# A change to a kernel

A Trainium2 kernel in Tile for eight cores. Each change is traced through the code before it is run; then its result is given, and at the end why.

## The inputs

From the reference program:

~~~python
kernel_name = 'mk_seq_preln_d1_jaxref_r4_6215c9'
~~~

The reference program's inputs, by name, type and shape, before any split over the cores:

~~~text
L0_attn_x: bfloat16 [8, 1024, 256]
L0_attn_in_proj_w: bfloat16 [1024, 256]
L0_attn_conv_w: bfloat16 [512, 512, 4]
L0_attn_conv_b: bfloat16 [512]
L0_attn_dt_w: bfloat16 [512, 512]
L0_attn_dt_b: bfloat16 [512]
L0_attn_A_log: bfloat16 [512, 16]
L0_attn_D: bfloat16 [512]
L0_attn_B_w: bfloat16 [16, 512]
L0_attn_C_w: bfloat16 [16, 512]
L0_attn_out_w: bfloat16 [256, 512]
L0_ffn_gate_w: bfloat16 [8, 256]
L0_ffn_w_gate: bfloat16 [8, 256, 352]
L0_ffn_w_up: bfloat16 [8, 256, 352]
L0_ffn_w_down: bfloat16 [8, 352, 256]
L0_ffn_sw_gate: bfloat16 [256, 352]
L0_ffn_sw_up: bfloat16 [256, 352]
L0_ffn_sw_down: bfloat16 [352, 256]
L0_ffn_shared_gate_w: bfloat16 [1, 256]
~~~

## The kernel

This version passes the check below.

~~~python
from contextlib import ExitStack, nullcontext
from concourse import mybir
from concourse.masks import make_identity
OP = mybir.AluOpType
ACT = mybir.ActivationFunctionType
BF = mybir.dt.bfloat16
F32 = mybir.dt.float32
C8 = ("core_a", "core_b", "hbm")
GROUPS = [list(range(8))]
T, DM, DI, NS = 1024, 256, 512, 16
YS = 4
MANUAL = {mybir.EngineType.Activation, mybir.EngineType.DVE, mybir.EngineType.PE}
SIZES = (384, 384, 256)
STARTS = (0, 384, 768)
NCH = len(SIZES)
LM = max(SIZES)
E, I = 8, 352
ITS = [(0, 128), (128, 128), (256, 96)]
EPS_A, EPS_B = 1.078125, 9.275972843170166e-07
EXPM5 = 0.006737946999085467
def input_shard_spec():
    return {"L0_attn_x": (C8, None, None), "L0_attn_conv_w": (C8, None, None)}
def kernel(tc, ins, outs):
    nc = tc.nc
    V, S, G, PE, SP = nc.vector, nc.scalar, nc.gpsimd, nc.tensor, nc.sync
    g = {k.split("_", 1)[1]: v for k, v in ins.items()}
    x_d = g["attn_x"]
    with ExitStack() as st:
        const = st.enter_context(tc.sbuf_pool(name="const", bufs=1))
        chk = st.enter_context(tc.sbuf_pool(name="chk", bufs=2))
        ring = st.enter_context(tc.sbuf_pool(name="ring", bufs=4))
        wk = st.enter_context(tc.sbuf_pool(name="wk", bufs=2))
        sm = st.enter_context(tc.sbuf_pool(name="sm", bufs=2))
        ident = const.tile([128, 128], BF, name="ident")
        make_identity(nc, ident[:])
        load_cm = tc.sbuf_pool(name="load", bufs=1)
        load = load_cm.__enter__()
        ps0_cm = tc.psum_pool(name="ps0", bufs=8)
        ps0 = ps0_cm.__enter__()
        def pst(shape, dt=F32):
            return ps0.tile(list(shape), dt, name="ps0_t", tag="ps0_t")
        cw = load.tile([64, DI * 4], BF, name="cw")
        SP.dma_start(out=cw[:], in_=g["attn_conv_w"][:, :, :].rearrange("o i k -> o (i k)"))
        ipx = load.tile([128, 4, DM], BF, name="ipx")
        SP.dma_start(out=ipx[:], in_=g["attn_in_proj_w"][0:DI, :].rearrange("(a p) c -> p a c", p=128))
        xs = const.tile([128, 8, DM], BF, name="xs")
        SP.dma_start(out=xs[:], in_=x_d[0, :, :].rearrange("(a p) c -> p a c", p=128))
        ipz = load.tile([128, 4, DM], BF, name="ipz")
        SP.dma_start(out=ipz[:], in_=g["attn_in_proj_w"][DI:2 * DI, :].rearrange("(a p) c -> p a c", p=128))
        dtw = load.tile([128, 4, DI], BF, name="dtw")
        SP.dma_start(out=dtw[:], in_=g["attn_dt_w"][:, :].rearrange("(a p) i -> p a i", p=128))
        bcw = load.tile([32, DI], BF, name="bcw")
        SP.dma_start(out=bcw[0:16, :], in_=g["attn_B_w"][:, :])
        SP.dma_start(out=bcw[16:32, :], in_=g["attn_C_w"][:, :])
        alog = load.tile([128, 4, NS], BF, name="alog")
        SP.dma_start(out=alog[:], in_=g["attn_A_log"][:, :].rearrange("(a p) n -> p a n", p=128))
        small = load.tile([128, 3, 4], BF, name="small")
        with nc.allow_non_contiguous_dma("per-channel vectors"):
            for k, nm in enumerate(("attn_conv_b", "attn_dt_b", "attn_D")):
                SP.dma_start(out=small[:, k, :], in_=g[nm][:].rearrange("(a p) -> p a", p=128))
        ow = const.tile([128, 2, DI], BF, name="ow")
        SP.dma_start(out=ow[:], in_=g["attn_out_w"][:, :].rearrange("(a p) i -> p a i", p=128))
        gw = const.tile([9, DM], BF, name="gw")
        SP.dma_start(out=gw[0:8, :], in_=g["ffn_gate_w"][:, :])
        SP.dma_start(out=gw[8:9, :], in_=g["ffn_shared_gate_w"][:, :])
        last_act, manual, last_pow = [None], [False], [None]
        def act(*args, **kw):
            if manual[0]:
                S.activation(*args, **kw)
                return
            with tc.issue_after(last_act[0]) if last_act[0] is not None else nullcontext():
                i = S.activation(*args, **kw)
            last_act[0] = i.ins if hasattr(i, "ins") else i
        mhalf = const.tile([128, 8], F32, name="mhalf")
        V.memset(mhalf[:], -0.5)
        pre = load.tile([128, 1], F32, name="pre")
        act(pre[:], mhalf[:, 0:1], ACT.Silu)
        zer = const.tile([1, 128], BF, name="zer")
        V.memset(zer[:], 0.0)
        NBM = LM // 64
        duT = [const.tile([128, NBM, 128], BF, name=f"duT{i}") for i in range(6)]
        Bd = [const.tile([128, NBM, NS, 64], BF, name=f"Bd{i}") for i in range(2)]
        for t_ in duT:
            V.memset(t_[64:128, :, :], 0.0)
        eps = const.tile([1, 2, 384], BF, name="eps")
        V.memset(eps[:, 0, :], EPS_A)
        V.memset(eps[:, 1, :], EPS_B)
        xnT = const.tile([128, 2, 3 + T], BF, name="xnT")
        V.memset(xnT[:, :, 0:3], 0.0)
        hl = const.tile([128, 4, NS], BF, name="hl")
        zs = const.tile([128, 4, T], BF, name="zs")
        def bd_pad(i, after):
            with tc.issue_after(after):
                G.memset(Bd[i][64:128, :, :, :], 0.0)
            SP.dma_start(out=Bd[i][64:65, :, :, :].rearrange("p a b c -> p (a b c)").rearrange("p (x y) -> p x y", y=384),
                        in_=eps[:, 1, :].unsqueeze(1).to_broadcast([1, 16, 384]))
        for i in range(6):
            SP.dma_start(out=duT[i][64:65, :, :].rearrange("p a c -> p (a c)").rearrange("p (x y) -> p x y", y=384),
                        in_=eps[:, 0, :].unsqueeze(1).to_broadcast([1, 2, 384]))
        def ln_stats(mv, src):
            stt = sm.tile([128, 6], F32, name="stt")
            V.bn_stats(stt[:], src)
            V.bn_aggr(mv, stt[:])
        def ln_rstd(mv, n):
            rs = sm.tile([128, n], F32, name="rs", padded_shape=[128, 8])
            ve = sm.tile([128, n], F32, name="ve", padded_shape=[128, 8])
            V.tensor_scalar(ve[:], mv[:, 0:n, 1], 1e-5, None, OP.add)
            pw_i = G.tensor_tensor(rs[:], ve[:], mhalf[:, 0:n], OP.pow)
            last_pow[0] = pw_i.ins if hasattr(pw_i, "ins") else pw_i
            return rs
        smf = const.tile([128, 3, 4], F32, name="smf")
        wcv = const.tile([128, 8, DI], BF, name="wcv")
        bcT = const.tile([128, 4, 32], BF, name="bcT")
        dtT = const.tile([128, 4, DI], BF, name="dtT")
        def conv(c, o, u, ps_):
            for _ in conv_steps(c, o, u, ps_, 8, now):
                pass
        def now(lag, fn):
            fn()
        def conv_steps(c, o, u, ps_, per, later):
            t0, L = STARTS[c], SIZES[c]
            pu = ps_((128, L))
            for n in range(8):
                k, cc_ = n // 2, n % 2
                PE.matmul(pu[:], lhsT=wcv[:, cc_ * 4 + k, o * 128:(o + 1) * 128], rhs=xnT[:, cc_, t0 + k:t0 + k + L],
                          start=(n == 0), stop=(n == 7))
                if n % per == per - 1 and n < 7:
                    yield
            later(1, lambda: S.activation(u[:, o, :], pu[:], ACT.Identity, bias=smf[:, 0, o:o + 1]))
            yield
        def new_u(c):
            return chk.tile([128, 4, SIZES[c]], BF, name=f"u{c}", bufs=1)
        man = tc.manual_schedule(engines=MANUAL)
        man.__enter__()
        manual[0] = True
        warm = pst((128, 128))
        for _ in range(28):
            PE.matmul(warm[:], lhsT=ident[:], rhs=ident[:], start=True, stop=True)
        mv1 = const.tile([128, 8, 2], F32, name="mv1")
        rs1 = []
        def stats(lo, hi):
            for tt in range(lo, hi):
                stt = sm.tile([128, 6], F32, name="stt")
                V.bn_stats(stt[:], xs[:, tt, :])
                V.bn_aggr(mv1[:, tt, :], stt[:])
            rs1.append(ln_rstd(mv1[:, lo:hi, :], hi - lo))
        xns = {}
        def normed(tt):
            xns[tt] = wk.tile([128, DM], BF, name="xn", bufs=3)
            V.tensor_scalar(xns[tt][:], xs[:, tt, :], mv1[:, tt, 0:1], rs1[tt // 4][:, tt % 4:tt % 4 + 1], OP.subtract, OP.mult)
        def to_xnT(tt):
            pt = pst((128, 2, 128), BF)
            for cc_ in range(2):
                PE.transpose(pt[:, cc_, :], xns[tt][:, cc_ * 128:(cc_ + 1) * 128], ident[:])
            S.copy(xnT[:, :, tt * 128 + 3:tt * 128 + 131], pt[:])
        stats(0, 4)
        stats(4, 8)
        cwT = load.tile([128, 4, 4, 64], BF, name="cwT")
        for k in range(4):
            p0 = pst((128, 4, 64), BF)
            for ib in range(4):
                PE.transpose(p0[:, ib, :], cw[:].rearrange("o (i k) -> o i k", k=4)[:, ib * 128:(ib + 1) * 128, k], ident[0:64, 0:64])
            S.copy(cwT[:, k, :, :], p0[:])
        mine = load.tile([128, 8, 64], BF, name="mine")
        for c in range(2):
            p1 = pst((128, 4, 64))
            for k in range(4):
                for ib in range(4):
                    PE.matmul(p1[:, k, :], lhsT=ipx[:, ib, c * 128:(c + 1) * 128], rhs=cwT[:, k, ib, :],
                              start=(ib == 0), stop=(ib == 3))
            S.copy(mine[:, c * 4:c * 4 + 4, :], p1[:])
        wcr = wcv[:].rearrange("p k (r o) -> p k r o", o=64)
        with tc.collective(replica_groups=GROUPS, shared_outs=[wcr], sems=1) as cc:
            (recv,) = cc.sems
            n_ = cc.remote_dma_broadcast_einops(wcr, mine[:], remote_sem=recv, repeat="R p k o -> S p k R o")
            cc.wait_inc(recv, n_, acquire=[wcr])
        bd_pad(0, last_pow[0])
        for tt in range(4):
            normed(tt)
        zT = const.tile([128, 2, DI], BF, name="zT")
        for c in range(2):
            p4 = pst((128, DI), BF)
            for a in range(4):
                PE.transpose(p4[:, a * 128:(a + 1) * 128], ipz[:, a, c * 128:(c + 1) * 128], ident[:])
            V.tensor_copy(zT[:, c, :], p4[:])
        for tt in range(4):
            to_xnT(tt)
        for tt in range(4, 8):
            normed(tt)
        for tt in range(4, 8):
            to_xnT(tt)
        def zproj(lo, n, o, al, cp):
            pz = al((128, n))
            for cc_ in range(2):
                PE.matmul(pz[:], lhsT=zT[:, cc_, o * 128:(o + 1) * 128], rhs=xnT[:, cc_, 3 + lo:3 + lo + n],
                          start=(cc_ == 0), stop=(cc_ == 1))
            cp(1, lambda: S.activation(zs[:, o, lo:lo + n], pz[:], ACT.Silu))
        for o in range(4):
            zproj(0, SIZES[0], o, pst, now)
        for ib in range(4):
            p2 = pst((128, DI), BF)
            for a in range(4):
                PE.transpose(p2[:, a * 128:(a + 1) * 128], dtw[:, a, ib * 128:(ib + 1) * 128], ident[:])
            V.tensor_copy(dtT[:, ib, :], p2[:])
        p5 = pst((128, 4, 32), BF)
        for ib in range(4):
            PE.transpose(p5[:, ib, :], bcw[:, ib * 128:(ib + 1) * 128], ident[0:32, 0:32])
        V.tensor_copy(bcT[:], p5[:])
        V.tensor_copy(smf[:], small[:])
        hdtb = const.tile([128, 4], F32, name="hdtb")
        V.tensor_scalar(hdtb[:], smf[:, 1, :], 0.5, None, OP.mult)
        An = const.tile([128, 4, NS], F32, name="An")
        act(An[:], alog[:], ACT.Exp)
        mx = load.tile([128, 1], F32, name="mx")
        V.tensor_reduce(mx[:], An[:].rearrange("p a n -> p (a n)"), mybir.AxisListType.X, OP.max)
        big = load.tile([128, 2], BF, name="big")
        V.memset(big[:, 1:2], 1.0)
        V.tensor_scalar(big[:, 0:1], mx[:], 5.0, None, OP.is_gt)
        V.tensor_scalar(An[:], An[:], -0.5, None, OP.mult)
        u0 = new_u(0)
        conv(0, 0, u0, pst)
        conv(0, 1, u0, pst)
        pf = pst((1, 1))
        PE.matmul(pf[:], lhsT=big[:, 0:1], rhs=big[:, 1:2], start=True, stop=True)
        flag = const.tile([1, 1], mybir.dt.int32, name="flag")
        V.tensor_scalar(flag[:], pf[:], 0.5, None, OP.is_gt)
        clip_on = nc.values_load(flag[0:1, 0:1], engines=(mybir.EngineType.DVE,), min_val=0, max_val=1)
        dD = const.tile([128, 4, 128], BF, name="dD")
        for a in range(4):
            V.tensor_scalar(dD[:, a, :], ident[:], smf[:, 2, a:a + 1], None, OP.mult)
        conv(0, 2, u0, pst)
        conv(0, 3, u0, pst)
        owT = const.tile([128, 4, DM], BF, name="owT")
        gT = const.tile([128, 2, 9], BF, name="gT")
        ps0_cm.__exit__(None, None, None)
        psw = st.enter_context(tc.psum_pool(name="psw", bufs=3, reuse_waits="tile"))
        psb = st.enter_context(tc.psum_pool(name="psb", bufs=2, reuse_waits="tile"))
        psy = st.enter_context(tc.psum_pool(name="psy", bufs=1, reuse_waits="tile"))
        pso = st.enter_context(tc.psum_pool(name="pso", bufs=1, reuse_waits="tile"))
        c_d = nc.dram_tensor("c_scr", [NCH, 16, LM], BF)
        w_d = nc.dram_tensor("w_scr", [NCH, 9, LM], BF)
        def ps(shape, dt=F32):
            return psw.tile(list(shape), dt, name="psm_t", tag="psm_t", bufs=2)
        def psa(shape, dt=F32):
            return psw.tile(list(shape), dt, name="psa_t", tag="psa_t", bufs=1)
        class Steps:
            def __init__(self):
                self.t, self.q = 0, []
            def later(self, lag, fn):
                self.q.append((self.t + lag, fn))
            def tick(self):
                self.t += 1
                due = [f for w, f in self.q if w <= self.t]
                self.q = [(w, f) for w, f in self.q if w > self.t]
                for f in due:
                    f()
        chunks = [dict(Cb={}, dt={}) for _ in range(NCH)]
        def load_c(c, q):
            L = SIZES[c]
            t = chk.tile([128, 4, L], BF, name=f"cb{q}", bufs=1, padded_shape=[128, 4, LM])
            SP.dma_start(out=t[:], in_=c_d[c, q * 4:q * 4 + 4, 0:L].unsqueeze(0).to_broadcast([128, 4, L]))
            chunks[c]["Cb"][q] = t
        def mk_bd(c, n0, nn, eng):
            NB = SIZES[c] // 64
            btk = chunks[c]["btk"]
            eng.tensor_tensor(Bd[c % 2][0:64, 0:NB, n0:n0 + nn, :],
                              btk[:, :, n0:n0 + nn].unsqueeze(3).to_broadcast([64, NB, nn, 64]),
                              ident[0:64, 0:64].unsqueeze(1).unsqueeze(1).to_broadcast([64, NB, nn, 64]), OP.mult)
        def mk_dt(c, o, later, lag=1):
            d, L = chunks[c], SIZES[c]
            NB = L // 64
            u = d["u"]
            pd = psa((128, L))
            for k in range(4):
                PE.matmul(pd[:], lhsT=dtT[:, k, o * 128:(o + 1) * 128], rhs=u[:, k, :], start=(k == 0), stop=(k == 3))
            def tanh():
                th = wk.tile([128, L], F32, name="th", padded_shape=[128, LM])
                S.activation(th[:], pd[:], ACT.Tanh, bias=hdtb[:, o:o + 1], scale=0.5)
                def mul():
                    dt = chk.tile([128, L], F32, name="dt", bufs=5, padded_shape=[128, LM])
                    d["dt"][o] = dt
                    V.tensor_scalar(dt[:], th[:], 2e-4 - 1.0, 1.0, OP.max, OP.add)
                    du = wk.tile([128, L], BF, name="du", padded_shape=[128, LM])
                    V.scalar_tensor_tensor(du[:], dt[:], 2.0, u[:, o, :], OP.min, OP.mult)
                    def tr():
                        pt = psa((64, NB, 128), BF)
                        for tb in range(NB):
                            PE.transpose(pt[:, tb, :], du[:, tb * 64:(tb + 1) * 64], ident[:])
                        if c == 0 and o == 0:
                            V.tensor_copy(duT[0][0:64, 0:NB, :], pt[:])
                        else:
                            later(lag, lambda: S.copy(duT[(c * 4 + o) % 6][0:64, 0:NB, :], pt[:]))
                    if c == 0 and o == 0:
                        d["tr0"] = tr
                    else:
                        later(lag, tr)
                later(2 * lag, mul)
            later(lag, tanh)
        def mk_b(c, later, al=None):
            d, L = chunks[c], SIZES[c]
            NB, u = L // 64, d["u"]
            pbt = (al or psa)((64, NB, NS))
            for tb in range(NB):
                for k in range(4):
                    PE.matmul(pbt[:, tb, :], lhsT=u[:, k, tb * 64:(tb + 1) * 64], rhs=bcT[:, k, 0:16], start=(k == 0), stop=(k == 3))
            def ev():
                d["btk"] = wk.tile([64, NB, NS], BF, name="btk", padded_shape=[64, NBM, NS])
                V.tensor_scalar(d["btk"][:], pbt[:], 0.5, None, OP.mult)
            later(1, ev)
        def mk_c(c, later, al=None):
            d, L = chunks[c], SIZES[c]
            pb = (al or psa)((16, L))
            for k in range(4):
                PE.matmul(pb[:], lhsT=bcT[:, k, 16:32], rhs=d["u"][:, k, :], start=(k == 0), stop=(k == 3))
            def ev():
                bcs = wk.tile([16, L], BF, name="bcs", padded_shape=[16, LM])
                S.copy(bcs[:], pb[:])
                SP.dma_start(out=c_d[c, :, 0:L], in_=bcs[:])
            later(1, ev)
        def phase_conv(c, per):
            chunks[c]["u"] = new_u(c)
            for o in range(4):
                yield from conv_steps(c, o, chunks[c]["u"], ps, per, later)
                yield
        def phase_dt(c, gap):
            mk_b(c, later)
            yield
            yield
            mk_c(c, later)
            yield
            yield
            for i in range(max(16, 3 * gap + 1)):
                if i < 16:
                    mk_bd(c, i, 1, G)
                if i % gap == 0 and i // gap < 4:
                    mk_dt(c, i // gap, later)
                yield
        def first():
            for o in range(1, 4):
                mk_dt(0, o, later)
                for _ in range(5):
                    yield
                if o == 1:
                    bd_pad(1, last_pow[0])
            for _ in range(18):
                yield
            for ib in range(0, 4, 2):
                p4 = ps((128, 2, 2, 128), BF)
                for i in range(2):
                    for a in range(2):
                        PE.transpose(p4[:, i, a, :], ow[:, a, (ib + i) * 128:(ib + i + 1) * 128], ident[:])
                later(2, lambda p4=p4, ib=ib: V.tensor_copy(owT[:, ib:ib + 2, :], p4[:].rearrange("p i a b -> p i (a b)")))
                yield
                yield
            p6 = ps((128, 2, 16), BF)
            for c in range(2):
                PE.transpose(p6[:, c, 0:9], gw[:, c * 128:(c + 1) * 128], ident[0:9, 0:9])
            later(2, lambda: V.tensor_copy(gT[:], p6[:, :, 0:9]))
            for _ in range(16):
                yield
            burst[0] = True
            for o in range(4):
                for lo in (SIZES[0], SIZES[0] + (T - SIZES[0]) // 2):
                    zproj(lo, (T - SIZES[0]) // 2, o, ps, later)
                    yield
            burst[0] = False
        a_t, py_t, burst, n_exp, bcp = {}, {}, [False], [0], []
        def exp_one():
            c, i = divmod(n_exp[0], 64)
            if c >= NCH:
                return
            o, n = divmod(i, 16)
            L = SIZES[c]
            k = n_exp[0] // 8
            if i % 8 == 0:
                a_t[k] = ring.tile([128, 8, L], BF, name="a", bufs=4, padded_shape=[128, 8, LM])
            act(a_t[k][:, n % 8, :], chunks[c]["dt"][o][:], ACT.Exp, scale=An[:, o, n:n + 1])
            n_exp[0] += 1
        def exp_ok():
            c, i = divmod(n_exp[0], 64)
            return c < NCH and i // 16 in chunks[c]["dt"]
        h_t, pb_t = {}, {}
        def emit_b(gi):
            c, i = divmod(gi, 64)
            if c >= NCH:
                return
            o, n = divmod(i, 16)
            L = SIZES[c]
            with tc.high_priority(offset=400):
                pb = psb.tile([128, L], F32, name="pb", padded_shape=[128, 512])
                for tb in range(L // 64):
                    PE.matmul(pb[:, tb * 64:(tb + 1) * 64], lhsT=duT[(c * 4 + o) % 6][:, tb, :], rhs=Bd[c % 2][:, tb, n, :],
                              start=True, stop=True)
            pb_t[gi] = pb
        def scan_one(c, i):
            o, n = divmod(i, 16)
            q = n // 4
            L = SIZES[c]
            if n % 4 == 0:
                h_t[c, o, q] = ring.tile([128, 4, L], BF, name="h", bufs=7, padded_shape=[128, 4, LM])
            h = h_t[c, o, q]
            a = a_t[c * 8 + i // 8]
            if i % 8 == 0:
                with tc.If(clip_on != 0):
                    V.tensor_scalar(a[:], a[:], EXPM5, None, OP.max)
            V.tensor_tensor_scan(h[:, n % 4, :], a[:, n % 8, :], pb_t.pop(c * 64 + i)[:],
                                 0.0 if c == 0 else hl[:, o, n:n + 1], op0=OP.mult, op1=OP.add)
            if n % 4 == 3:
                late = o == 3 and q >= 2
                if c < NCH - 1:
                    (V if late else G).tensor_copy(hl[:, o, q * 4:q * 4 + 4], h[:, :, L - 1])
                (V if late else G).tensor_tensor(h[:], h[:], chunks[c]["Cb"][q][:], OP.mult)
        def y_mm(c, o, n):
            d = chunks[c]
            L = SIZES[c]
            h = h_t[c, o, n // 4]
            if n == 0:
                py_t[0] = psy.tile([128, L], F32, name="py", padded_shape=[128, 512])
                PE.matmul(py_t[0][:], lhsT=dD[:, o, :], rhs=d["u"][:, o, :], start=True, stop=False)
            py = py_t[0]
            PE.matmul(py[:], lhsT=ident[:], rhs=h[:, n % 4, :], start=False, stop=(n == 15))
            if n == 15:
                if o == 0:
                    d["yg"] = chk.tile([128, 4, L], BF, name="yg", bufs=1, padded_shape=[128, 4, LM])
                later(2, lambda: V.tensor_tensor(d["yg"][:, o, :], py[:], zs[:, o, STARTS[c]:STARTS[c] + L], OP.mult))
        y_at = {}
        for c in range(NCH):
            for o in range(4):
                for n in range(16):
                    e = o * 16 + n // 4 * 4 + 3
                    lag = (4, 3, 3)[c]
                    w = 16 * o + 4 * lag + max(n, 3 + n // 2)
                    if o == 3:
                        w = (66, 62, 61)[c] + n // 4
                    y_at.setdefault(c * 64 + w, []).append((c, o, n))
        main = Steps()
        later = main.later
        def scan(c, gens):
            for i in range(64):
                gi = c * 64 + i
                main.tick()
                for s0, g_ in gens:
                    if i >= s0:
                        next(g_, None)
                for key in y_at.pop(gi, ()):
                    y_mm(*key)
                cnt = 0
                while not burst[0] and exp_ok() and cnt < (2 if n_exp[0] - gi < (10 if gi < 32 else 22) else 1) and n_exp[0] < 8 * (gi // 8 + 4):
                    exp_one()
                    cnt += 1
                scan_one(c, i)
                if c == 0 or (8, 7)[c - 1] < i < (23, 20)[c - 1]:
                    pd = pso.tile([128, 4, DM], F32, name="pos")
                    N_ = 256 if c == 0 else 512
                    PE.matmul(pd[:].rearrange("p a b -> p (a b)")[:, 0:N_], lhsT=ident[:], rhs=wcv[:, 0, 0:N_], start=True, stop=True)
                emit_b(gi + 2)
                if c + 1 < NCH and i >= 48 and i % 4 == 3:
                    load_c(c + 1, (i - 48) // 4)
            for _, g_ in gens:
                for _ in g_:
                    main.tick()
        def keep_warm(k):
            t = pso.tile([128, 4, DM], F32, name="pos")
            for _ in range(k):
                PE.matmul(t[:, 0:2, :], lhsT=ident[:], rhs=wcv[:, 0, :].rearrange("p (a b) -> p a b", a=2), start=True, stop=True)
        pre_o = {}
        def early_oproj(c):
            for tt in range(SIZES[c] // 128):
                pre_o[tt] = (psa, ps)[tt % 2]((128, DM))
                for k in range(3):
                    PE.matmul(pre_o[tt][:], lhsT=chunks[c]["yg"][:, k, tt * 128:(tt + 1) * 128], rhs=owT[:, k, :],
                              start=(k == 0), stop=False)
        def moe(c):
            d = chunks[c]
            L = SIZES[c]
            TT, T0 = L // 128, STARTS[c] // 128
            last = c == NCH - 1
            bc = bcp[0]
            def go(n=1):
                for _ in range(n):
                    yield
            x1 = bc.tile([128, TT, DM], F32, name="x1", padded_shape=[128, LM // 128, DM])
            x2T = bc.tile([128, 2, L], BF, name="x2T", padded_shape=[128, 2, LM])
            wT = bc.tile([9, L], BF, name="wT", padded_shape=[9, LM])
            mv = sm.tile([128, 8, 2], F32, name="mv")
            for tt in range(TT):
                def oproj(tt=tt):
                    po = pre_o[tt] if last else ps((128, DM))
                    for k in range(3 if last else 0, 4):
                        PE.matmul(po[:], lhsT=d["yg"][:, k, tt * 128:(tt + 1) * 128], rhs=owT[:, k, :],
                                  start=(k == 0), stop=(k == 3))
                    later(1, lambda: V.tensor_tensor(x1[:, tt, :], po[:], xs[:, T0 + tt, :], OP.add))
                    later(2, lambda: ln_stats(mv[:, tt, :], x1[:, tt, :]))
                oproj()
                if not last:
                    yield from go()
            if last:
                keep_warm(8)
            yield from go()
            yield from go()
            rs = ln_rstd(mv, TT)
            yield from go(4)
            for tt in range(TT):
                def norm(tt=tt):
                    x2 = wk.tile([128, DM], BF, name="xn", bufs=3)
                    V.tensor_scalar(x2[:], x1[:, tt, :], mv[:, tt, 0:1], rs[:, tt:tt + 1], OP.subtract, OP.mult)
                    def tr():
                        pt = ps((128, 2, 128), BF)
                        for cc_ in range(2):
                            PE.transpose(pt[:, cc_, :], x2[:, cc_ * 128:(cc_ + 1) * 128], ident[:])
                        later(1, lambda: S.copy(x2T[:, :, tt * 128:(tt + 1) * 128], pt[:]))
                    later(1, tr)
                norm()
                yield from go()
            sl, wts, xes = {}, {}, {}
            def psbt(shape):
                return psb.tile(list(shape), F32, name="pb", padded_shape=[128, 512])
            def weights(e):
                if e >= 9:
                    return
                if last and e >= 3:
                    big_ = ring.tile([128, 8, LM], BF, name="a", bufs=4)
                    flat = big_[:].rearrange("p a b -> p (a b)")
                    wg = flat[:, 0:2 * I].rearrange("p (a b) -> p a b", a=2)
                    wu = flat[:, 2 * I:4 * I].rearrange("p (a b) -> p a b", a=2)
                    hw = ring.tile([128, 4, LM], BF, name="h", bufs=7)
                    wd = hw[:].rearrange("p a b -> p (a b)")[:, 0:3 * DM].rearrange("p (a b) -> p a b", a=3)
                else:
                    wg = bc.tile([128, 2, I], BF, name="wg", bufs=3)[:]
                    wu = bc.tile([128, 2, I], BF, name="wu", bufs=4)[:]
                    wd = bc.tile([128, 3, DM], BF, name="wd", bufs=3)[:]
                sg_, su_, sd_ = ((g["ffn_w_gate"][e, :, :], g["ffn_w_up"][e, :, :], g["ffn_w_down"][e, :, :]) if e < 8 else
                                 (g["ffn_sw_gate"][:, :], g["ffn_sw_up"][:, :], g["ffn_sw_down"][:, :]))
                SP.dma_start(out=wg, in_=sg_.rearrange("(c p) i -> p c i", p=128))
                SP.dma_start(out=wu, in_=su_.rearrange("(c p) i -> p c i", p=128))
                SP.dma_start(out=wd[:, 0:2, :], in_=sd_[0:256, :].rearrange("(k p) h -> p k h", p=128))
                SP.dma_start(out=wd[0:96, 2, :], in_=sd_[256:352, :])
                wts[e] = (wg, wu, wd)
            def gate(e, it, lag=1, al=None):
                o, sz = ITS[it]
                if it == 0:
                    weights(e)
                pg = (al or (psa if c and it == 0 else ps))((128, L))
                for cc_ in range(2):
                    PE.matmul(pg[0:sz, :], lhsT=wts[e][0][:, cc_, o:o + sz], rhs=x2T[:, cc_, :], start=(cc_ == 0), stop=(cc_ == 1))
                def silu():
                    sl[e, it] = bc.tile([128, L], BF, name="sl", bufs=10, padded_shape=[128, LM])
                    act(sl[e, it][0:sz, :], pg[0:sz, :], ACT.Silu)
                later(lag, silu)
            def mk_xe(e):
                if e >= 9:
                    return
                xe = bc.tile([128, 2, L], BF, name="xe", bufs=3, padded_shape=[128, 2, LM])
                xes[e] = xe
                if last:
                    pwb = psy.tile([128, L], F32, name="py", padded_shape=[128, 512])
                    PE.matmul(pwb[:], lhsT=ident[0:9, e:e + 1].to_broadcast([9, 128]), rhs=wT[:], start=True, stop=True)
                    later(1, lambda: V.tensor_tensor(xe[:], x2T[:], pwb[:].unsqueeze(1).to_broadcast([128, 2, L]), OP.mult))
                else:
                    (V if e < 3 else G).tensor_tensor(xe[:], x2T[:], wb[:, e, :].unsqueeze(1).to_broadcast([128, 2, L]), OP.mult)
            def ups(e, it):
                wu, wd = wts[e][1:]
                o, sz = ITS[it]
                pu = psb.tile([128, L], F32, name="pb", padded_shape=[128, 512]) if last else ps((128, L))
                for cc_ in range(2):
                    PE.matmul(pu[0:sz, :], lhsT=wu[:, cc_, o:o + sz], rhs=xes[e][:, cc_, :], start=(cc_ == 0), stop=(cc_ == 1))
                def mul():
                    av = bc.tile([128, L], BF, name="av", bufs=4, padded_shape=[128, LM])
                    V.tensor_tensor(av[0:sz, :], sl[e, it][0:sz, :], pu[0:sz, :], OP.mult)
                    def down():
                        for tt in range(TT):
                            PE.matmul(pos[:, tt, :], lhsT=av[0:sz, tt * 128:(tt + 1) * 128], rhs=wd[0:sz, it, :],
                                      start=False, stop=(e == 8 and it == 2), skip_group_check=True)
                    later(1, down)
                later(1, mul)
            yield from go(2)
            pl = ps((128, TT, 9))
            for tt in range(TT):
                for cc_ in range(2):
                    PE.matmul(pl[:, tt, :], lhsT=x2T[:, cc_, tt * 128:(tt + 1) * 128], rhs=gT[:, cc_, :],
                              start=(cc_ == 0), stop=(cc_ == 1))
            if last:
                gate(0, 0, 6)
                gate(0, 1, 6)
                gate(0, 2, 6, psbt)
                gate(1, 0, 6, psbt)
                pos = pso.tile([128, 4, DM], F32, name="pos")
                PE.matmul(pos[:, 0:2, :], lhsT=zer[:], rhs=wcv[0:1, 0, :].rearrange("p (a b) -> p a b", a=2),
                          start=True, stop=False, skip_group_check=True)
            yield from go()
            lg = sm.tile([128, TT, 9], F32, name="lg", padded_shape=[128, 4, 9])
            V.tensor_copy(lg[:], pl[:])
            m8 = sm.tile([128, TT, 8], F32, name="m8", padded_shape=[128, 4, 8])
            for tt in range(TT):
                V.max(m8[:, tt, :], lg[:, tt, 0:8])
            we = sm.tile([128, TT, 9], F32, name="we", padded_shape=[128, 4, 9])
            V.memset(we[:, :, 8:9], 1.0)
            V.tensor_tensor(we[:, :, 0:8], lg[:, :, 0:8], m8[:, :, 1:2].to_broadcast([128, TT, 8]), OP.is_ge)
            su = sm.tile([128, TT], F32, name="su", padded_shape=[128, 4])
            V.tensor_tensor(su[:], m8[:, :, 0], m8[:, :, 1], OP.add)
            lm = sm.tile([128, TT, 9], F32, name="lm", padded_shape=[128, 4, 9])
            V.tensor_scalar(lm[:, :, 8:9], lg[:, :, 8:9], 0.5, None, OP.mult)
            V.scalar_tensor_tensor(lm[:, :, 0:8], su[:].unsqueeze(2).to_broadcast([128, TT, 8]), -0.5, lg[:, :, 0:8],
                                   OP.mult, OP.add)
            yield from go(1)
            S.activation(lm[:], lm[:], ACT.Tanh)
            yield from go()
            V.tensor_scalar(lm[:], lm[:], 0.5, 0.5, OP.mult, OP.add)
            w9 = sm.tile([128, TT, 9], BF, name="w9", padded_shape=[128, 4, 9])
            V.tensor_tensor(w9[:], lm[:], we[:], OP.mult)
            yield from go()
            pw = ps((9, TT, 128), BF)
            for tt in range(TT):
                PE.transpose(pw[:, tt, :], w9[:, tt, :], ident[:])
            yield from go()
            (V.tensor_copy if last else S.copy)(wT[:], pw[:].rearrange("p a b -> p (a b)"))
            if not last:
                SP.dma_start(out=w_d[c, :, 0:L], in_=wT[:])
                wb = bc.tile([128, 9, L], BF, name="wb", padded_shape=[128, 9, LM])
                SP.dma_start(out=wb[:], in_=w_d[c, :, 0:L].unsqueeze(0).to_broadcast([128, 9, L]))
            if not last:
                pos = pso.tile([128, 4, DM], F32, name="pos")
                for i in range((TT + 1) // 2):
                    PE.matmul(pos[:, 2 * i:2 * i + 2, :], lhsT=zer[:], rhs=wcv[0:1, 0, :].rearrange("p (a b) -> p a b", a=2),
                              start=True, stop=False, skip_group_check=True)
            yield from go()
            if last:
                gates = [(e, it) for e in range(9) for it in range(3)][4:]
                mk_xe(0)
                gate(*gates.pop(0))
                yield from go()
                mk_xe(1)
                yield from go()
                gate(*gates.pop(0))
                for e in range(9):
                    for it in range(3):
                        ups(e, it)
                        if gates:
                            gate(*gates.pop(0))
                        yield from go()
                        if it == 1:
                            mk_xe(e + 2)
            else:
                for e0 in range(0, 9, 3):
                    lst = [(e, it) for e in range(e0, e0 + 3) for it in range(3)]
                    burst[0] = True
                    for i, (e, it) in enumerate(lst):
                        gate(e, it)
                        if i % 2 or i == 8:
                            yield from go()
                    yield from go()
                    burst[0] = False
                    if e0 == 0:
                        yield from go(3)
                        for e in range(3):
                            mk_xe(e)
                            yield from go()
                    for i, (e, it) in enumerate(lst):
                        ups(e, it)
                        if it == 2:
                            mk_xe(e + 3)
                        if i % 2 or i == 8:
                            yield from go()
            yield from go(2)
            fin = bc.tile([128, TT, DM], BF, name="fin", padded_shape=[128, LM // 128, DM])
            d["fin"] = fin
            for tt in range(TT):
                V.tensor_tensor(fin[:, tt, :], pos[:, tt, :], x1[:, tt, :], OP.add)
        def send(c):
            TT = SIZES[c] // 128
            for i0 in range(0, TT, 2):
                ix = range(i0, min(TT, i0 + 2))
                got = [bcp[0].tile([128, 8, DM], BF, name="got", bufs=2) for _ in ix]
                with tc.collective(replica_groups=GROUPS, shared_outs=[t_[:] for t_ in got], sems=len(got)) as cc:
                    ks = [cc.remote_dma_broadcast_einops(t_[:], chunks[c]["fin"][:, i, :], remote_sem=sem, repeat="R p f -> S p R f")
                          for t_, i, sem in zip(got, ix, cc.sems)]
                    for t_, k, sem in zip(got, ks, cc.sems):
                        cc.wait_inc(sem, k, acquire=[t_[:]])
                for t_, i in zip(got, ix):
                    t0 = STARTS[c] + i * 128
                    SP.dma_start(out=outs[0][:, t0:t0 + 128, :].rearrange("r p f -> p r f"), in_=t_[:])
        chunks[0]["u"] = u0
        d0, u0q = chunks[0], Steps()
        mk_dt(0, 0, now)
        mk_b(0, u0q.later, ps)
        u0q.tick()
        mk_c(0, now, ps)
        for q in range(4):
            load_c(0, q)
        mk_bd(0, 0, 2, V)
        d0["tr0"]()
        for n in range(6, 16, 2):
            mk_bd(0, n, 2, G)
        for _ in range(8):
            exp_one()
        emit_b(0)
        emit_b(1)
        mk_bd(0, 2, 1, V)
        for n in range(3, 6):
            later(n - 2, lambda n=n: mk_bd(0, n, 1, V))
        load_cm.__exit__(None, None, None)
        bcp.append(st.enter_context(tc.sbuf_pool(name="bc", bufs=1, reuse_waits="tile")))
        scan(0, [(0, first()), (1, phase_conv(1, 2)), (25, phase_dt(1, 8)), (30, phase_conv(2, 2))])
        scan(1, [(0, phase_dt(2, 12)), (7, moe(0))])
        send(0)
        scan(2, [(4, moe(1))])
        send(1)
        early_oproj(NCH - 1)
        for w in sorted(y_at):
            for key in y_at[w]:
                y_mm(*key)
        main.tick()
        main.tick()
        for _ in moe(NCH - 1):
            main.tick()
        man.__exit__(None, None, None)
        send(NCH - 1)
~~~

## The check

Each version is built for the chip and then run in the instruction-level simulator with its race detector on. The run must end, and the outputs must be finite and agree with the reference within bounds. A version can fail by a data race, a semaphore race, a deadlock, NaN or inf, wrong values, a read of memory that it has not written, or a refusal by the build. The simulator fills memory that was never written with NaN and refuses most reads of bytes that still belong to an earlier tile. Tile gives a tile its slot at its first write; tiles of one tag take their slots in the order in which the code first writes them, while other ready work may be reordered; a deadlock over slots is found when the kernel is built.

## Change 1, to the kernel above

~~~diff
--- before.py
+++ after.py
@@ -274,7 +274,7 @@
             for k in range(4):
                 PE.matmul(pd[:], lhsT=dtT[:, k, o * 128:(o + 1) * 128], rhs=u[:, k, :], start=(k == 0), stop=(k == 3))
             def tanh():
-                th = wk.tile([128, L], F32, name="th", padded_shape=[128, LM])
+                th = wk.tile([128, L], F32, name="th", bufs=1, padded_shape=[128, LM])
                 S.activation(th[:], pd[:], ACT.Tanh, bias=hdtb[:, o:o + 1], scale=0.5)
                 def mul():
                     dt = chk.tile([128, L], F32, name="dt", bufs=5, padded_shape=[128, LM])
@@ -456,14 +456,11 @@
                 emit_b(gi + 2)
                 if c + 1 < NCH and i >= 48 and i % 4 == 3:
                     load_c(c + 1, (i - 48) // 4)
-            for _, g_ in gens:
-                for _ in g_:
-                    main.tick()
         def keep_warm(k):
             t = pso.tile([128, 4, DM], F32, name="pos")
             for _ in range(k):
                 PE.matmul(t[:, 0:2, :], lhsT=ident[:], rhs=wcv[:, 0, :].rearrange("p (a b) -> p a b", a=2), start=True, stop=True)
-        pre_o = {}
+        pre_o, tail, rest = {}, [False], []
         def early_oproj(c):
             for tt in range(SIZES[c] // 128):
                 pre_o[tt] = (psa, ps)[tt % 2]((128, DM))
@@ -479,9 +476,36 @@
             def go(n=1):
                 for _ in range(n):
                     yield
-            x1 = bc.tile([128, TT, DM], F32, name="x1", padded_shape=[128, LM // 128, DM])
-            x2T = bc.tile([128, 2, L], BF, name="x2T", padded_shape=[128, 2, LM])
-            wT = bc.tile([9, L], BF, name="wT", padded_shape=[9, LM])
+            x1 = bc.tile([128, TT, DM], F32, name="x1l" if last else "x1")
+            x2T = bc.tile([128, 2, L], BF, name="x2Tl" if last else "x2T")
+            wT = bc.tile([9, L], BF, name="wTl" if last else "wT")
+            sl, wts, xes = {}, {}, {}
+            def psbt(shape):
+                return psb.tile(list(shape), F32, name="pb", padded_shape=[128, 512])
+            def weights(e):
+                if e >= 9 or e in wts:
+                    return
+                if last:
+                    big_ = ring.tile([128, 8, LM], BF, name="a", bufs=4)
+                    flat = big_[:].rearrange("p a b -> p (a b)")
+                    wg = flat[:, 0:2 * I].rearrange("p (a b) -> p a b", a=2)
+                    wu = flat[:, 2 * I:4 * I].rearrange("p (a b) -> p a b", a=2)
+                    hw = ring.tile([128, 4, LM], BF, name="h", bufs=7)
+                    wd = hw[:].rearrange("p a b -> p (a b)")[:, 0:3 * DM].rearrange("p (a b) -> p a b", a=3)
+                else:
+                    wg = bc.tile([128, 2, I], BF, name="wg", bufs=3)[:]
+                    wu = bc.tile([128, 2, I], BF, name="wu", bufs=3)[:]
+                    wd = bc.tile([128, 3, DM], BF, name="wd", bufs=3)[:]
+                sg_, su_, sd_ = ((g["ffn_w_gate"][e, :, :], g["ffn_w_up"][e, :, :], g["ffn_w_down"][e, :, :]) if e < 8 else
+                                 (g["ffn_sw_gate"][:, :], g["ffn_sw_up"][:, :], g["ffn_sw_down"][:, :]))
+                SP.dma_start(out=wg, in_=sg_.rearrange("(c p) i -> p c i", p=128))
+                SP.dma_start(out=wu, in_=su_.rearrange("(c p) i -> p c i", p=128))
+                SP.dma_start(out=wd[:, 0:2, :], in_=sd_[0:256, :].rearrange("(k p) h -> p k h", p=128))
+                SP.dma_start(out=wd[0:96, 2, :], in_=sd_[256:352, :])
+                wts[e] = (wg, wu, wd)
+            if last:
+                weights(0)
+                weights(1)
             mv = sm.tile([128, 8, 2], F32, name="mv")
             for tt in range(TT):
                 def oproj(tt=tt):
@@ -494,8 +518,6 @@
                 oproj()
                 if not last:
                     yield from go()
-            if last:
-                keep_warm(8)
             yield from go()
             yield from go()
             rs = ln_rstd(mv, TT)
@@ -512,30 +534,6 @@
                     later(1, tr)
                 norm()
                 yield from go()
-            sl, wts, xes = {}, {}, {}
-            def psbt(shape):
-                return psb.tile(list(shape), F32, name="pb", padded_shape=[128, 512])
-            def weights(e):
-                if e >= 9:
-                    return
-                if last and e >= 3:
-                    big_ = ring.tile([128, 8, LM], BF, name="a", bufs=4)
-                    flat = big_[:].rearrange("p a b -> p (a b)")
-                    wg = flat[:, 0:2 * I].rearrange("p (a b) -> p a b", a=2)
-                    wu = flat[:, 2 * I:4 * I].rearrange("p (a b) -> p a b", a=2)
-                    hw = ring.tile([128, 4, LM], BF, name="h", bufs=7)
-                    wd = hw[:].rearrange("p a b -> p (a b)")[:, 0:3 * DM].rearrange("p (a b) -> p a b", a=3)
-                else:
-                    wg = bc.tile([128, 2, I], BF, name="wg", bufs=3)[:]
-                    wu = bc.tile([128, 2, I], BF, name="wu", bufs=4)[:]
-                    wd = bc.tile([128, 3, DM], BF, name="wd", bufs=3)[:]
-                sg_, su_, sd_ = ((g["ffn_w_gate"][e, :, :], g["ffn_w_up"][e, :, :], g["ffn_w_down"][e, :, :]) if e < 8 else
-                                 (g["ffn_sw_gate"][:, :], g["ffn_sw_up"][:, :], g["ffn_sw_down"][:, :]))
-                SP.dma_start(out=wg, in_=sg_.rearrange("(c p) i -> p c i", p=128))
-                SP.dma_start(out=wu, in_=su_.rearrange("(c p) i -> p c i", p=128))
-                SP.dma_start(out=wd[:, 0:2, :], in_=sd_[0:256, :].rearrange("(k p) h -> p k h", p=128))
-                SP.dma_start(out=wd[0:96, 2, :], in_=sd_[256:352, :])
-                wts[e] = (wg, wu, wd)
             def gate(e, it, lag=1, al=None):
                 o, sz = ITS[it]
                 if it == 0:
@@ -561,7 +559,7 @@
             def ups(e, it):
                 wu, wd = wts[e][1:]
                 o, sz = ITS[it]
-                pu = psb.tile([128, L], F32, name="pb", padded_shape=[128, 512]) if last else ps((128, L))
+                pu = psbt((128, L)) if last or tail[0] else ps((128, L))
                 for cc_ in range(2):
                     PE.matmul(pu[0:sz, :], lhsT=wu[:, cc_, o:o + sz], rhs=xes[e][:, cc_, :], start=(cc_ == 0), stop=(cc_ == 1))
                 def mul():
@@ -582,11 +580,6 @@
             if last:
                 gate(0, 0, 6)
                 gate(0, 1, 6)
-                gate(0, 2, 6, psbt)
-                gate(1, 0, 6, psbt)
-                pos = pso.tile([128, 4, DM], F32, name="pos")
-                PE.matmul(pos[:, 0:2, :], lhsT=zer[:], rhs=wcv[0:1, 0, :].rearrange("p (a b) -> p a b", a=2),
-                          start=True, stop=False, skip_group_check=True)
             yield from go()
             lg = sm.tile([128, TT, 9], F32, name="lg", padded_shape=[128, 4, 9])
             V.tensor_copy(lg[:], pl[:])
@@ -625,7 +618,13 @@
                               start=True, stop=False, skip_group_check=True)
             yield from go()
             if last:
-                gates = [(e, it) for e in range(9) for it in range(3)][4:]
+                gates = [(e, it) for e in range(9) for it in range(3)][2:]
+                while rest:
+                    next(rest[0], 1) == 1 and rest.pop()
+                    main.tick()
+                pos = pso.tile([128, 4, DM], F32, name="pos")
+                PE.matmul(pos[:, 0:2, :], lhsT=zer[:], rhs=wcv[0:1, 0, :].rearrange("p (a b) -> p a b", a=2),
+                          start=True, stop=False, skip_group_check=True)
                 mk_xe(0)
                 gate(*gates.pop(0))
                 yield from go()
@@ -659,13 +658,15 @@
                         ups(e, it)
                         if it == 2:
                             mk_xe(e + 3)
-                        if i % 2 or i == 8:
+                        if c == 1 or i % 2 or i == 8:
                             yield from go()
-            yield from go(2)
+            yield from go(2 if c else 4)
             fin = bc.tile([128, TT, DM], BF, name="fin", padded_shape=[128, LM // 128, DM])
             d["fin"] = fin
             for tt in range(TT):
                 V.tensor_tensor(fin[:, tt, :], pos[:, tt, :], x1[:, tt, :], OP.add)
+            if not last:
+                send(c)
         def send(c):
             TT = SIZES[c] // 128
             for i0 in range(0, TT, 2):
@@ -701,17 +702,20 @@
         load_cm.__exit__(None, None, None)
         bcp.append(st.enter_context(tc.sbuf_pool(name="bc", bufs=1, reuse_waits="tile")))
         scan(0, [(0, first()), (1, phase_conv(1, 2)), (25, phase_dt(1, 8)), (30, phase_conv(2, 2))])
-        scan(1, [(0, phase_dt(2, 12)), (7, moe(0))])
-        send(0)
-        scan(2, [(4, moe(1))])
-        send(1)
+        moes = [moe(c) for c in range(NCH)]
+        scan(1, [(0, phase_dt(2, 12)), (7, moes[0])])
+        scan(2, [(0, moes[0]), (4, moes[1])])
+        tail[0] = True
+        rest.append(moes[1])
         early_oproj(NCH - 1)
         for w in sorted(y_at):
             for key in y_at[w]:
                 y_mm(*key)
         main.tick()
         main.tick()
-        for _ in moe(NCH - 1):
+        for _ in moes[2]:
             main.tick()
+            if rest and next(rest[0], 1) == 1:
+                rest.pop()
         man.__exit__(None, None, None)
         send(NCH - 1)
~~~

### Trace

1. The diff, hunk by hunk.
   - `th` goes from 2 slots to `bufs=1` (pool `wk`).
   - `scan` loses its closing loop, which drained each generator with `main.tick()`.
   - `tail` and `rest` are new Python state.
   - `x1`, `x2T` and `wT` get the tags `x1l`, `x2Tl`, `wTl` for the last chunk. `sl`, `psbt` and `weights` move up. `wu` has 3 slots. The last chunk takes all its weights from ring tags `a` and `h`, and loads experts 0 and 1 early.
   - `keep_warm(8)` goes.
   - `ups` uses `psbt` (tag `pb`) when `last or tail[0]`.
   - The last chunk issues two early gates instead of four; its `pos` is opened after a loop that drains `rest`.
   - For c=1 every `ups` yields; the final wait is `go(2 if c else 4)`; `send(c)` moves into `moe`.
   - The driver keeps generators in `moes`, carries `moes[0]` into scan 2 and `moes[1]` into the tail.

2. `th`, one slot. ACT writes it in `tanh`, V reads it in `mul` two ticks later. Calls to `mk_dt` are 5, 8 or 12 steps apart, so each `mul` is emitted before the next `tanh`: a call at i=0 gives `tanh` at 1 and `mul` at 3, and the next `tanh` comes at 6. Chunk 0, o=0 uses `now`, so both are emitted at once. The next ACT write waits for a V read that is earlier in V's order. No cycle.

3. Does anything now go undrained in scan 0? `first()` has 15 + 18 + 4 + 16 + 8 = 61 yields. Started at 0, it ends at i=61 and reaches `burst[0] = False`. `phase_conv(1,2)` has 5 yields for each of 4 o, 20 in all, and ends at i=21. `phase_dt(1,8)` has 4 + 25 = 29 yields from i=25 and ends at 54; its last `mk_dt` is at i=53, with `tanh` 54, `mul` 56, `tr` 57, copy 58. `phase_conv(2,2)` from 30 ends at 50. All complete inside the 64 trips.

4. Scan 1. `phase_dt(2,12)` has 4 + 37 = 41 yields and ends at i=41. `moes[0]` starts at i=7 and gets 57 calls of `next`. Its yields for c=0:
   - the three `oproj`: y1 to y3; two `go()`: y4, y5; `go(4)`: y9; three `norm`: y12; `go(2)`: y14
   - after `pl` y15, `go(1)` y16, after `Tanh` y17, after `w9` y18, after `pw` y19, after `pos` y20
   - e0=0: gates 5, `go()` 1, `go(3)` 3, `mk_xe` 3, `ups` 5, reaching y37
   - e0=3 and e0=6: 5 + 1 + 5 = 11 each, reaching y48 and y59
   - `go(4)`: y60 to y63; call 64 emits `fin` and `send(0)`.
   So scan 1 ends at y57.

5. Scan 2 resumes `moes[0]` at i=0: y58 at i=0, y59 at 1, y60 at 2, y61 at 3, y62 at 4, y63 at 5, and `fin` at i=6. The last `ups` of chunk 0 is emitted on the call ending at y59 (i=1), so its `mul` is at 2 and `down` at 3, which `fin` follows correctly.

6. When does `moes[1]` first touch what chunk 0 still uses? It starts at i=4. Its first call creates tile `x1`, emits `oproj(0)` and queues `later(1, lambda: V.tensor_tensor(x1[:, tt, :], po[:], xs[:, T0 + tt, :], OP.add))`. The tick at i=5 runs it, ahead of the generators of that trip. Thus V's emitted order holds the write of chunk 1's `x1` at i=5, then chunk 0's `V.tensor_tensor(fin[:, tt, :], pos[:, tt, :], x1[:, tt, :], OP.add)` at i=6.

7. Do the two have separate slots? The name is `"x1l" if last else "x1"`, and `last` is `c == NCH - 1`, true only for c=2. Chunks 0 and 1 share tag `x1`. The pool is `tc.sbuf_pool(name="bc", bufs=1, reuse_waits="tile")` and the `x1` call gives no `bufs`, so there is one slot. Chunk 1's tile takes it at its first write, which must wait until chunk 0's tile is released, and that needs every access of it, the three `fin` reads included.

8. Could the `fin` reads move ahead of the write? `MANUAL` contains `mybir.EngineType.DVE`, and `man` stays open until after the last `moe`. V's order is therefore the code's order: the write at i=5 precedes the reads at i=6, both on the same engine. The Trainium skill's PSUM page gives VectorE a strict FIFO queue. The write waits for a release that only later instructions of its own queue can bring: a cycle. With two waits instead of four, `fin` would be emitted at i=4 before the write at i=5, so the two extra yields matter.

9. Other shared names in the overlap. `x2T` of chunk 1 is first written after its `norm` steps, well after i=6. Chunk 0's `pos` is read at i=6; the dummy `pos` tiles of scan 2 start at i=8 (`7 < i < 20`). `mv` has two slots. These close.

10. Space. `x1l` 2048 + `x2Tl` 1024 + `wTl` 512 add 3584 bytes per partition; one `th` (1536) and one `wu` (1408) remove 2944, a net 640. With 32-byte rounding: const 73152, chk 31232, ring 46080, wk 6528, sm 1792, bc 54016, in all 212800. The Trainium skill's SBUF page puts usable space at about 208 KiB, 212992 bytes. It fits only narrowly, unless unseen allocations count; a refusal is possible but not shown.

11. The tail. `moes[1]` has y20, then 21 + 15 + 15 to y71, and `go(2)` to y73. Scan 2 gives it 60 calls, leaving the gate of (8,2) and all `ups` of e=6..8 for the tail. `early_oproj` takes one `psa_t` and one of two `psm_t`; the remaining gate takes the other, and the `ups` take `pb`, free after the scans. The last chunk's `pos` is opened only after `while rest` empties, so `fin(1)` has been emitted before it. `sl` has 10 slots: nine of chunk 1, then the two early gates whose `silu` fires 6 ticks after call 11, after the first `ups` of chunk 1 have been consumed. Weights: `a` has 4 and `h` 7 slots; gates lead by four positions, and `weights(4)` reuses expert 0 after its `ups`. `e in wts` stops double loads. No second cycle appears here.

12. Weighing. The `x1` cycle in steps 5 to 8 holds on every schedule, since DVE order is fixed by hand, and slot deadlocks are found when the kernel is built, before any value exists. The tight space sum ranks below it, as it still fits on the printed lines. The forecast is a deadlock: chunk 1's first `x1` write waits on V for chunk 0's `fin`, which stands behind it on V.

Verdict before the run: it deadlocks (chance of passing: 6 in 100).

### Result

The version deadlocked.

~~~text
concourse.bass_interp.DeadlockException: Deadlock detected!
Tile wg_3859 (needed by I-3862, InstDMACopy from kernel.py::501) is waiting for a slot of tag 'wg' (without tag= or offset=, a tile's tag is its name) of pool 'bc' (bufs=3); all of that tag's slots are held by wg_3523, wg_3553, wg_3591.
Tile a_3335 (needed by I-3336, InstActivation from kernel.py::69) is waiting for a slot of tag 'a' (without tag= or offset=, a tile's tag is its name) of pool 'ring' (bufs=4); all of that tag's slots are held by a_2632, a_2882, a_3122, a_3211.
Tile wu_3860 (needed by I-3863, InstDMACopy from kernel.py::502) is waiting for a slot of tag 'wu' (without tag= or offset=, a tile's tag is its name) of pool 'bc' (bufs=3); all of that tag's slots are held by wu_3524, wu_3554, wu_3592.
Tile x1_3220 (needed by I-3237, InstTensorTensor from kernel.py::516) is waiting for a slot of tag 'x1' (without tag= or offset=, a tile's tag is its name) of pool 'bc' (bufs=1); all of that tag's slots are held by x1_1910.
Tile wd_3861 (needed by I-3864, InstDMACopy from kernel.py::503) is waiting for a slot of tag 'wd' (without tag= or offset=, a tile's tag is its name) of pool 'bc' (bufs=3); all of that tag's slots are held by wd_3525, wd_3555, wd_3593.
Tile pb_3245 (needed by I-3246, InstMatmult from kernel.py::392) is waiting for a slot of tag 'pb' (without tag= or offset=, a tile's tag is its name) of pool 'psb' (bufs=2); all of that tag's slots are held by pb_3215, pb_3232.
If the tiles on a line above must be live at the same time, raise bufs= for their tag or give some of them another tag.
Core 0, ins I-3244, InstTensorScalarPtr from kernel.py::406 deadlocked waiting for instruction I-3237, InstTensorTensor from kernel.py::516 to start in instruction I-3244
Core 0, ins I-3247, InstMatmult from kernel.py::392 deadlocked waiting for instruction I-3246, InstMatmult from kernel.py::392 to start in instruction I-3247
[cut]
~~~

## Trying a fix

Step 8 found it: `x1_3220`, needed by I-3237, waits for `x1_1910`, whose last reads stand behind it on DVE; I-3244 waits likewise. `go(2 if c else 4)` set it off. With two waits `fin` precedes the write; a second `x1` slot would need 3072 bytes. The message is cut.

~~~diff
--- before.py
+++ after.py
@@ -661,5 +661,5 @@
                         if c == 1 or i % 2 or i == 8:
                             yield from go()
-            yield from go(2 if c else 4)
+            yield from go(2)
             fin = bc.tile([128, TT, DM], BF, name="fin", padded_shape=[128, LM // 128, DM])
             d["fin"] = fin
~~~

Chunk 0's `fin` now comes on call 62, at i=4 of scan 2, one trip after its last `down`; chunk 1's `x1` write comes in the tick of i=5. The tail keeps its order: `moes[1]` ends on call 74, before the last `pos` opens, and its `sl`, `pb` and `psm_t` slots close. New risks are small. The remaining ones are the space total, only narrowly under the limit, and the collective now issued inside the scan. Chance of passing: 82 in 100.

The patched version passed the check.

The run confirms that `go(2)` cures the fault and that the space total fits; the patched version was not run on a chip. No order is added: `fin` and `send(0)` come two trips earlier, and only chunk 0's two extra waits are given up. The margin is one trip. "I-3244 waits likewise" is inexact: it waits for I-3237 to start, not for a slot. No other printed place needs mending, since the last chunk has its own `x1l`.

## Why change 1 failed

The rule is that a tile's slot is free for the next tile of its tag only after every access of the old one; under a manual engine order, with one slot for the tag, a last access placed behind the new tile's first write on the same engine can never come. It follows from the single `x1` slot and from `MANUAL` holding DVE to code order. Before the change, `scan`'s closing loop drained `moe(0)`, its `fin` reads included, before `moe(1)` began.

On a chip. The build stops while the instructions are being ordered, so no program exists and nothing reaches a chip.

The trace in hindsight. The forecast was right, and steps 5 to 8 decided it. Step 9 holds: chunk 1's first `norm` comes on its tenth call, at i=13, and its `x2T` copy lands two ticks later, at i=15. Step 10 left space open; the patched version keeps the same tiles and built, so they fit. Step 11's tail lay beyond the stop; the patched version likewise carries `moes[1]` into the tail, and passed.

To carry over. When two generators of one body are made to overlap under a manual engine order, for each tag they share compare the trip that emits the last access of the tile whose slot is to be reused (with one slot, the tile just before) with the trip that emits the new tile's first write, counting the tick delay of `later`. Where both are on one engine whose order is fixed, the last access must come first.
